# A change to a kernel

A Trainium2 kernel in raw Bass for eight cores. Each change is traced through the code before it is run; then its result is given, and at the end why.

## The inputs

From the reference program:

~~~python
kernel_name = 'mk_seq_preln_d1_jaxref_1024_4bc8af'
~~~

The reference program's inputs, by name, type and shape, before any split over the cores:

~~~text
L0_attn_x: float32 [4, 4096, 1024]
L0_attn_Wq: float32 [1024, 1024]
L0_attn_bq: float32 [1024]
L0_attn_Wk: float32 [1024, 1024]
L0_attn_bk: float32 [1024]
L0_attn_Wv: float32 [1024, 1024]
L0_attn_bv: float32 [1024]
L0_attn_Wo: float32 [1024, 1024]
L0_attn_bo: float32 [1024]
L0_ffn_wqkv: float32 [2, 1024, 1536]
L0_ffn_q_scale: float32 [2, 64]
L0_ffn_k_scale: float32 [2, 64]
L0_ffn_wo: float32 [2, 512, 1024]
L0_ffn_ln_g: float32 [2, 1024]
L0_ffn_ln_b: float32 [2, 1024]
L0_ffn_w1: float32 [2, 1024, 5460]
L0_ffn_b1: float32 [2, 5460]
L0_ffn_w2: float32 [2, 2730, 1024]
L0_ffn_b2: float32 [2, 1024]
~~~

## The kernel

This version passes the check below. Parts that the changes do not touch are left out, as marked.

~~~python
import numpy as np
import ml_dtypes
import contextlib
import dataclasses
import concourse.bass as bass
import concourse.mybir as mybir
from concourse.bass_utils import run_bass_kernel_spmd
# ... lines 8 to 13 stand in the diff
B, T, DIM = 4, 4096, 1024
HEADS, HD = 8, 64
HID = 2730
NJ = 22
NEG = -30000.0
TINY = 1e-24
# ... lines 20 to 26 left out
GW = 384
NG = 6
RING = 1152
# ... lines 30 to 32 left out
def kcol(u):
    return (u - 128) % RING
# ... lines 35 to 69 left out
KVG = [KvGroup(0, 0, 128, 0, 0), KvGroup(0, 128, 384, 4, 0)]
# ... lines 71 to 73 left out
KV0 = [2, 9]
TILES = []
# ... lines 76 to 82 left out
NT = len(TILES)
GT = [[k for k in range(NT) if TILES[k].l == f // NG and TILES[k].g == f % NG] for f in range(2 * NG)]
GN = [sum(TILES[k].m for k in ks) for ks in GT]
def kv_jobs(kg):
    G = KVG[kg]
    return [(1, p) for p in range(4)] + ([(0, p) for p in range(4)] if G.qn else [])
QK0, V0 = [0], [0]
# ... lines 90 to 95 left out
W2N0 = [sum(2 * len(GT[k]) for k in range(f)) for f in range(2 * NG + 1)]
W2OF = {(W2N[_n][1], W2N[_n][2]): _n for _n in range(len(W2N))}
class Order:
    def __init__(self):
        self.steps, self.by, self.turn, self.count = [], {}, dict(a=0, t=0, v=0, b0=0, b1=0), {}
    def put(self, kind, **at):
        s = Step(kind, **at)
        s.n = self.count.get(kind, 0)
# ... lines 104 to 110 stand in the diff
            s.v = self.turn["v"] - 1
        for b in holds:
            if b == "a":
                s.a = self.turn[b]
            elif b == "t":
                s.t = self.turn[b]
            elif b == "v":
                s.v = self.turn[b]
            elif b == "b0":
                s.b0 = self.turn[b]
            else:
                s.b1 = self.turn[b]
            self.turn[b] += 1
        self.steps.append(s)
        self.by[kind, s.n] = s
def outer_part(o):
# ... lines 127 to 145 left out
    for i in range(NWT + 7):
# ... lines 147 to 163 left out
        if i < NWT:
            o.put("os", i=i)
            o.put("oe", i=i)
        if 0 <= i - 3 < NWT:
            o.put("ox2", i=i - 3)
        if i % 2 == 1 and i // 2 < 8:
            o.put("w1c", l=0, i=i // 2)
# ... lines 171 to 210 stand in the diff
        out += [("xtl", dict(l=0)), ("wx", dict(l=0)), ("wold", dict(l=1))]
    if f == 2 * NG - 1:
        out += [("xtl", dict(l=1)), ("wx", dict(l=1))]
    if f == NG:
        out += [("w2ld", dict(l=1)), ("b2ld", dict(l=1))]
# ... lines 216 to 223 stand in the diff
    lo, hi = (W2N0[f], W2N0[f + 1]) if f >= 0 else (0, 0)
# ... lines 225 to 245 stand in the diff
                    out.append(("rx", dict(i=n + 2)))
                out.append(("w2", dict(l=l, g=f, i=n, h=W2N[n][2], j0=j0, j1=j1)))
            else:
                out.append(("wp", dict(l=l, i=n, h=W2N[n][2], j0=j0, j1=j1)))
            if j1 == NJ:
                out.append(("we", dict(l=l, i=n)))
                out.append(("st", dict(l=l, i=n)))
# ... lines 253 to 260 stand in the diff
        goal, half = len(parts) * (k + 1) // slots, len(parts) * (2 * k + 1) // (2 * slots)
# ... lines 262 to 276 stand in the diff
            out.append(("T", dict(i=units[k - 2][0], h=units[k - 2][1])))
        ffn(goal)
# ... lines 279 to 287 stand in the diff
                    later.setdefault(k + 2, []).append(("ln", dict(i=at)))
                    later.setdefault(k + 3, []).append(("l2", dict(i=at, g=nxt)))
                    if f >= 0 and at == GT[nxt][0]:
                        later.setdefault(k + 1, []).append(("rl", dict(i=hi - 1)))
        out += later.get(k, [])
    return out, started
# ... lines 294 to 309 stand in the diff
        part, left = b_part(f)
        for kind, at in part:
            o.put(kind, **at)
    o.put("end")
    return o
ORDER = whole_order()
STEPS, BY = ORDER.steps, ORDER.by
# ... lines 317 to 348 left out
    sc = base[None, :] ** power[:, None]
    dup = lambda a: np.concatenate([a, a], axis=1)
    cos, sin, sc = dup(np.cos(fr)), dup(np.sin(fr)), dup(sc)
    sign = np.where(np.arange(HD) < 32, -1.0, 1.0)[None, :]
    tabs = [8.0 * cos * sc, 8.0 * sin * sc * sign, cos / sc, sin / sc * sign]
    return np.stack([np.tile(a.T, (2, 1)) for a in tabs], axis=1).astype(bfloat16)
def _masks(t0):
    r, c = np.arange(128)[:, None], np.arange(640)[None, :]
    out = []
    for i in range(5):
        bad = (c < r) | (c > r + 512) | (t0 + 128 * i + c < 0)
# ... lines 360 to 365 stand in the diff
    ra, rb = (64 - first) % 64 or 64, 128 if first == 0 else (64 - first) + 64
    c = np.arange(64)
    rows = np.zeros((NWT, 3, 16, 64), np.float32)
    for i in range(NWT):
        lo = t0 + 128 * i
# ... lines 371 to 378 left out
    left = np.stack([np.ones(128), np.ones(128), r < ra, r < rb]).astype(bfloat16)
# ... lines 380 to 394 left out
def _prep_core(inp, b, s):
# ... lines 396 to 400 left out
    xs = np.zeros((NXT * 128, DIM), np.float32)
    xs[tok >= 0] = x[tok[tok >= 0]]
    cols = lambda a: np.ascontiguousarray(np.asarray(a).reshape(-1, 128).T)
    left, rows = _outer_mask_rows(t0)
    masks, mini = _masks(t0 + 0)
# ... lines 406 to 418 stand in the diff
        "rot": _rotary_tables(win),
        "zero": np.zeros((128, 512), np.float32),
        "zerob": np.zeros((128, 8, 125), bfloat16),
# ... lines 422 to 428 left out
    for l in range(2):
# ... lines 430 to 435 left out
        w1, b1 = np.asarray(inp["L0_ffn_w1"][l]), np.asarray(inp["L0_ffn_b1"][l])
# ... lines 437 to 448 left out
def build_program():
    nc = bass.Bass("TRN2", target_bir_lowering=False)
    es = contextlib.ExitStack()
    def din(name, shape, dt=F32):
        return nc.dram_tensor(name, list(shape), dt, kind="ExternalInput").ap()
# ... lines 454 to 462 stand in the diff
    orows_d = din("orows", [NWT, 3, DIM], BF16)
    rot_d = din("rot", [128, 4, WIN], BF16)
    zero_d = din("zero", [128, 512])
    zerob_d = din("zerob", [128, 8, 125], BF16)
    fw_d = [din(nm, [128, 8, DIM]) for nm in ("wk", "wv", "wqT", "wout")]
# ... lines 468 to 477 left out
    out_d = nc.dram_tensor("out", [NOWN, DIM], F32, kind="ExternalOutput").ap()
    def dsp(name, shape, dt=F32):
        return nc.dram_tensor(name, list(shape), dt, kind="Internal").ap()
# ... lines 481 to 487 left out
    def sem(name):
        return es.enter_context(nc.semaphore(name))
    with es:
# ... lines 491 to 499 stand in the diff
        eps = sbt("epsb", [128, 1], F32)
        qk = [sbt(f"qkb{l}", [128, 2], F32) for l in range(2)]
        lgb = [sbt(f"lgbb{l}", [128, 16], F32) for l in range(2)]
        b1 = [sbt(f"b1b{l}", [128, 44], F32) for l in range(2)]
# ... lines 504 to 507 left out
        wo = sbt("wob", [128, 4096], BF16)
# ... lines 509 to 517 left out
        e2 = contextlib.ExitStack()
        fw = [sbt(nm, [128, 8 * DIM], BF16, e2) for nm in ("wkb", "wvb", "wqTb", "woutb")]
# ... lines 520 to 527 stand in the diff
        e2 = contextlib.ExitStack()
        x2r = [sbt(f"x2r{i}", [128, DIM], F32, e2) for i in range(8)]
        se = [sbt(f"se{i}", [128, DIM], F32, e2) for i in range(2)]
        po = [sbt(f"po{i}", [128, DIM], BF16, e2) for i in range(3)]
# ... lines 532 to 539 left out
        kr = sbt("kring", [128, 4 * RING], BF16)
        vr = sbt("vring", [128, 9 * 512], BF16)
        qb = sbt("qb", [128, 4 * 388], BF16)
        rot = sbt("rotb", [128, 4 * GW], BF16)
# ... lines 544 to 553 stand in the diff
        xin = [sbt(f"xin{i}", [128, DIM], F32) for i in range(2)]
        hn = sbt("hn", [128, DIM], BF16)
# ... lines 556 to 567 left out
        ptb = es.enter_context(nc.psum_tensor("pt", [128, 1024], BF16))[:]
        pv = es.enter_context(nc.psum_tensor("pv", [128, 512], F32))[:]
        ptf, pvb = ptb.bitcast(F32), pv.bitcast(BF16)
        pab = [pa[i].bitcast(BF16) for i in range(2)]
        full_a, free_a = [sem("full_a0"), sem("full_a1")], [sem("free_a0"), sem("free_a1")]
        full_t, free_t = sem("full_t"), sem("free_t")
        full_v, free_v = sem("full_v"), sem("free_v")
        full_b = [sem("full_b0"), sem("full_b1")]
        free_b = [sem("free_b0"), sem("free_b1")]
        s_c0, s_c1, s_zf = sem("const_first"), sem("const"), sem("zero_fill")
        s_x = [sem(f"x_in{i}") for i in range(6)]
        s_fw = [sem(f"fold_w{i}") for i in range(4)]
        s_mk = [sem(f"mask_rows{i}") for i in range(6)]
        s_xo = [sem(f"xo_in{i}") for i in range(8)]
        s_x2s = [sem(f"x2_out{i}") for i in range(8)]
        s_xfs = [sem(f"xf_out{i}") for i in range(3)]
        s_arow = sem("bias_row")
        s_xts = [sem(f"xT_out{i}") for i in range(2)]
        s_w1c = [sem(f"w1_cast{i}") for i in range(8)]
        s_w1c1 = sem("w1_cast_second")
        s_wq, s_wo, s_w2, s_b2 = sem("wqkv_in"), sem("wo_in"), sem("w2_in"), sem("b2_in")
        s_w1 = [sem(f"w1_in{i}") for i in range(RW1)]
        s_w2c, s_w2b = sem("w2_cast_second"), sem("w2_in_second")
        s_xtl, s_tw, s_tail = sem("tail_in"), sem("tail_add"), sem("tail_out")
        s_xT, s_rot = sem("xT_in"), sem("rot_in")
        s_xin = [sem(f"xin_in{i}") for i in range(2)]
        s_ms = [sem(f"mid_out{i}") for i in range(2)]
        s_rl = [sem(f"rs_in{i}") for i in range(4)]
        s_x2l = [sem(f"x2_in{i}") for i in range(2)]
        s_rst = [sem(f"rs_out{i}") for i in range(4)]
        s_x1s = [sem(f"x1T_out{i}") for i in range(2)]
        s_init = sem("init")
        s_st, s_ln, s_rstd, s_xn, s_pi = (sem(nm) for nm in ("x_stat", "x_ln", "x_rstd", "x_norm", "x_sum"))
        s_sumd, s_suma = sem("summ_dve"), sem("summ_act")
        s_ra, s_oe, s_on = sem("xo_bias"), sem("o_exp"), sem("o_norm")
# ... lines 603 to 619 stand in the diff
        def sync_program(sy):
            sy.dma_start(out=ident, in_=ident_d).then_inc(s_c0, 16)
            sy.dma_start(out=xr[0], in_=xs_d[0]).then_inc(s_x[0], 16)
            sy.dma_start(out=ind, in_=ind_d).then_inc(s_c0, 16)
            for s in STEPS:
                k, i, n, l = s.kind, s.i, s.n, s.l
                if k == "x":
# ... lines 627 to 629 left out
                    if j < NXT:
                        if j >= 6:
# ... lines 632 to 638 stand in the diff
                            sy.dma_start(out=dst, in_=src).then_inc(s_c1, 16)
                        sy.dma_start(out=xT_d[0][:, :, 0:1].rearrange("c p u -> p c u"),
# ... lines 641 to 659 left out
                elif k == "b2ld":
                    if l == 1:
                        sy.wait_ge(s_rad, W2N0[NG])
                    sy.dma_start(out=b2b, in_=b2_d[l][0:1, :].partition_broadcast(128)).then_inc(s_b2, 16)
                elif k == "w1l":
                    if i >= RW1:
                        sy.wait_ge(full_b[1], BY["w1", i - RW1].b1 + 1)
# ... lines 667 to 672 left out
                elif k == "kvl":
                    G = KVG[s.g]
# ... lines 675 to 681 left out
                    if l == 1:
                        for q in range(2):
                            last = [m for m in range(2 * 19) if m % 2 == q
# ... lines 685 to 694 left out
                elif k == "xl":
# ... lines 696 to 705 left out
                    src, r0 = xf_d if X.l == 0 else x1_d, own(X.q0)
# ... lines 707 to 714 left out
                elif k == "xtl":
# ... lines 716 to 720 left out
                    src = xf_d if l == 0 else x1_d
# ... lines 722 to 754 left out
        def gpsimd_program(gp):
            gp.memset(eps, EPS)
            gp.memset(tiny, TINY).then_inc(s_init, 1)
            for s in STEPS:
# ... lines 759 to 844 left out
                elif k == "st":
# ... lines 846 to 848 left out
                    dst = x1_d if X.l == 0 else out_d
# ... lines 850 to 861 left out
        def tensor_program(t):
            t.wait_ge(s_c0, 16 * N_C0)
            for s in STEPS:
                k, i, n, l = s.kind, s.i, s.n, s.l
                ps, a = slot_a(s.a)
                if k == "x":
                    t.wait_ge(s_xn, i + 1)
                    if i < NWT:
                        dst, full, free, turn = ((ptb, full_t, free_t, s.t) if i % 2 == 0 else
# ... lines 871 to 947 left out
                elif k == "ox2":
                    t.wait_ge(free_t, BY["ot", i].t + 1)
# ... lines 950 to 958 left out
                elif k == "oy":
                    t.wait_ge(s_oc, i + 1)
                    t.wait_ge(free_v, s.v)
                    for c in range(8):
                        mm = t.transpose(pvb[:, 128 * c:128 * c + 128], xfb[i % 2][:, 128 * c:128 * c + 128], ident)
                    mm.then_inc(full_v, 1)
                elif k == "kq":
                    G = KVG[s.g]
                    off, w = (0, G.wd) if s.h else (G.wd - G.qn, G.qn)
                    f0 = 128 * i + (512 if s.h else 0)
                    if n == QK0[s.g]:
                        t.wait_ge(s_xT, 32 * (s.g + 1))
                        t.wait_ge(s_wq, 16 * (G.l + 1))
                    t.wait_ge(free_a[s.a % 2], a)
                    for c in range(8):
                        mm = t.matmul(ps[:, 0:w], wqkv[:, 1536 * c + f0:1536 * c + f0 + 128],
                                      xTb[:, GW * c + off:GW * c + off + w], start=(c == 0), stop=(c == 7))
# ... lines 976 to 988 stand in the diff
                                      wqkv[:, 1536 * c + 1024:1536 * c + 1536], start=(c == 0), stop=(c == 7))
                    mm.then_inc(full_a[s.a % 2], 1)
                elif k == "S":
# ... lines 992 to 998 stand in the diff
                        kc += RING * (h // 2)
                        t.matmul(ps[0:X.m, p:p + w], qb[ro:ro + 64, q0:q0 + X.m], kr[ro:ro + 64, kc:kc + w],
# ... lines 1001 to 1005 left out
                elif k == "T":
                    X = TILES[i]
                    t.wait_ge(s_nrm, n + 1)
                    t.wait_ge(free_t, s.t)
# ... lines 1010 to 1012 left out
                    mm.then_inc(full_t, 1)
                elif k == "A":
                    X, h = TILES[i], s.h
                    ro = 64 * (h % 2)
                    t.wait_ge(free_t, BY["T", n].t + 1)
                    if h == 0:
                        for q, no in enumerate(v_last(X.l, X.g)):
                            t.wait_ge(free_a[q], no)
                        t.wait_ge(free_v, s.v)
# ... lines 1022 to 1072 left out
                elif k in ("w2", "wp"):
# ... lines 1074 to 1076 left out
                    if k == "w2" and i == W2N0[f]:
                        t.wait_ge(free_b[1], BY["w1", NJ * f + NJ - 1].b1 + 1)
                        t.wait_ge(s_w2b if l else s_w2, 32)
                    if k == "w2":
                        t.wait_ge(free_b[hf], s.b1 if hf else s.b0)
# ... lines 1082 to 1097 left out
        def scalar_program(sc):
            def rstd(st, m, ln_sem, ln_no, done):
                sc.activation(out=st[0:m, 2:3], in_=st[0:m, 1:2], func=AF.Ln, bias=eps[0:m, :]).then_inc(ln_sem, 1)
                sc.wait_ge(ln_sem, ln_no)
                sc.activation(out=st[0:m, 3:4], in_=st[0:m, 2:3], func=AF.Exp, scale=-0.5).then_inc(done, 1)
            sc.preload_act_table_set("natural_log_exp_and_others")
            sc.wait_ge(s_init, 1)
            gelu_set = False
# ... lines 1106 to 1112 stand in the diff
                    sc.preload_act_table_set("gelu_and_others")
                    gelu_set = True
                if k == "x":
                    sc.wait_ge(s_st, i + 1)
                    rstd(sta[:, 4 * (i % 4):4 * (i % 4) + 4], 128, s_ln, i + 1, s_rstd)
                elif k == "xe":
                    X = BY["x", i]
                    if i % 2 == 0:
                        sc.wait_ge(full_t, X.t + 1)
                        sc.copy(out=xnT[i], in_=ptb).then_inc(free_t, 1)
                    else:
                        sc.wait_ge(full_v, X.v + 1)
                        sc.copy(out=xnT[i], in_=pvb).then_inc(free_v, 1)
                elif k == "f_sum":
                    sc.wait_ge(s_pi, NXT)
                    sc.copy(out=summ[:, 512:1024], in_=pg[0:64, 512:1024]).then_inc(s_suma, 1)
                elif k == "f_v":
                    sc.wait_ge(s_c1, 16 * N_C1)
                    sc.wait_ge(full_a[s.a % 2], a + 1)
                    for p in range(8):
                        for hh in (0, 64):
                            ev = sc.activation(out=VTb[hh:hh + 64, 128 * p + hh:128 * p + hh + 64],
                                               in_=ps[hh:hh + 64, 64 * p:64 * p + 64], func=AF.Identity,
                                               bias=bvf[hh:hh + 64, p:p + 1])
                    ev.then_inc(free_a[s.a % 2], 1)
                elif k in ("f_a", "f_b") and i % 2 == 0:
                    sc.wait_ge(full_a[s.a % 2], a + 1)
                    dst = Aw if k == "f_a" else Bw
# ... lines 1141 to 1143 left out
                elif k == "oe":
                    S = BY["os", i].a
                    sc.wait_ge(free_a[S % 2], S // 2 + 1)
                    if i >= 3:
                        sc.wait_ge(full_t, BY["ot", i - 3].t + 1)
                    sc.activation(out=po[i % 3], in_=se[i % 2], func=AF.Exp).then_inc(s_oe, 1)
                elif k == "ot":
                    sc.wait_ge(full_t, s.t + 1)
                    if i >= 2:
                        sc.wait_ge(full_b[1], BY["ox2", i - 2].b1 + 1)
                    sc.copy(out=pto[i % 2], in_=ptb).then_inc(free_t, 1)
# ... lines 1155 to 1157 left out
                elif k == "oc":
                    sc.wait_ge(s_oap, i + 1)
                    if i >= 2:
                        sc.wait_ge(full_v, BY["oy", i - 2].v + 1)
                    sc.copy(out=xfb[i % 2], in_=xff[i % 3]).then_inc(s_oc, 1)
                elif k == "oy":
                    sc.wait_ge(full_v, s.v + 1)
                    if i >= 2:
                        sc.wait_ge(s_xts[i % 2], 16 * (i // 2))
                    sc.copy(out=xfT[i % 2], in_=pvb).then_inc(free_v, 1)
                elif k == "kq":
                    G = KVG[s.g]
# ... lines 1170 to 1190 stand in the diff
                    sc.copy(out=vr[:, v0:v0 + 512], in_=ps[:, 0:512]).then_inc(free_a[s.a % 2], 1)
                elif k == "S":
                    X = TILES[i]
                    m, w = X.m, 128 * X.nk
                    sc.wait_ge(s_mx, n + 1)
                    if n >= 3:
                        sc.wait_ge(full_t, BY["T", n - 3].t + 1)
                    sc.activation(out=pr[n % 3][0:m, 0:w], in_=ps[0:m, 0:w], func=AF.Exp,
                                  bias=ng[0:m, n % 4:n % 4 + 1],
                                  accum_out=ng[0:m, 4 + n % 4:5 + n % 4]).then_inc(free_a[s.a % 2], 1)
                elif k == "C" and n % 2 == 0:
                    X = TILES[i]
                    sc.wait_ge(full_t, BY["T", n].t + 1)
                    if n >= 2:
                        which, no = av_done(n - 2)
                        sc.wait_ge(full_v if which else s_av, no)
                    pick = lambda tt: tt.rearrange("p (j q) -> p j q", q=128)[:, 0:X.nk, 0:X.m]
                    sc.copy(out=pick(pT[0]), in_=pick(ptb)).then_inc(free_t, 1)
# ... lines 1209 to 1212 left out
                elif k == "w1":
                    w = GN[s.g]
                    sc.wait_ge(full_b[0], s.b0 + 1)
                    if n >= 2:
                        sc.wait_ge(free_b[1], BY["w1", n - 2].b1 + 1)
                    sc.activation(out=gl[n % 2][:, 0:w], in_=pg[:, 0:w], func=AF.Gelu,
                                  bias=b1[l][:, i:i + 1]).then_inc(free_b[0], 1)
                elif k == "xc":
                    f, at, hf = W2N[i]
                    m, W = TILES[at].m, BY["w2", i]
                    sc.wait_ge(free_b[hf], (W.b1 if hf else W.b0) + 1)
# ... lines 1224 to 1227 left out
                elif k == "xt":
                    f, at, hf = W2N[i]
                    m = TILES[at].m
                    sc.wait_ge(full_a[s.a % 2], a + 1)
                    if i >= 2:
# ... lines 1233 to 1238 stand in the diff
                v.bn_stats(out=bst[0:m, 6:12], in_=second)
                v.drain()
                v.bn_aggr(out=st[0:m, 0:2], in_=bst[0:m, 0:12].rearrange("p (k s) -> p k s", k=2)).then_inc(done, 1)
# ... lines 1242 to 1245 left out
            for s in STEPS:
# ... lines 1247 to 1256 left out
                elif k == "xa":
# ... lines 1258 to 1261 left out
                    v.tensor_scalar(out=xn[i % 4], in0=xr[i % 6], scalar1=st[:, 0:1], scalar2=st[:, 3:4],
                                    op0=OP.subtract, op1=OP.mult).then_inc(s_xn, 1)
                elif k == "f_sum":
                    v.wait_ge(s_pi, NXT)
                    v.tensor_copy(out=summ[:, 0:512], in_=pg[0:64, 0:512]).then_inc(s_sumd, 1)
# ... lines 1267 to 1284 left out
                elif k in ("f_a", "f_b") and i % 2 == 1:
                    v.wait_ge(full_a[s.a % 2], a + 1)
                    dst = Aw if k == "f_a" else Bw
# ... lines 1288 to 1290 left out
                elif k == "os":
                    nm = nmo[:, 64 * (i % 2):64 * (i % 2) + 16]
# ... lines 1293 to 1322 left out
                elif k == "ox2":
                    v.wait_ge(s_ra, i + 1)
                    x = x2r[i % 8]
                    for hf in range(2):
                        v.wait_ge(full_b[hf], (s.b1 if hf else s.b0) + 1)
                        v.tensor_tensor(out=x[:, 512 * hf:512 * hf + 512], in0=pg[:, 512 * hf:512 * hf + 512],
                                        in1=x[:, 512 * hf:512 * hf + 512], op=OP.add).then_inc(free_b[hf], 1)
                    v.drain()
# ... lines 1331 to 1333 left out
                elif k == "kr":
                    J, G = BY["kq", n], KVG[s.g]
                    off, w = (0, G.wd) if s.h else (G.wd - G.qn, G.qn)
# ... lines 1337 to 1358 stand in the diff
                    v.wait_ge(full_a[s.a % 2], a + 1)
                    v.tensor_reduce(out=ng[0:m, n % 4:n % 4 + 1], in_=ps[0:m, 0:w], axis=AX, op=OP.max,
                                    negate=True).then_inc(s_mx, 1)
                elif k == "N":
# ... lines 1363 to 1365 left out
                    S = BY["S", n].a
                    v.wait_ge(free_a[S % 2], S // 2 + 1)
                    v.reciprocal(out=rz, in_=ng[0:m, 4 + n % 4:5 + n % 4])
                    v.drain()
                    v.tensor_scalar(out=pr[n % 3][0:m, 0:w], in0=pr[n % 3][0:m, 0:w], scalar1=rz, scalar2=None,
                                    op0=OP.mult).then_inc(s_nrm, 1)
                elif k == "C" and n % 2 == 1:
                    X = TILES[i]
                    v.wait_ge(full_t, BY["T", n].t + 1)
                    if n >= 2:
                        which, no = av_done(n - 2)
# ... lines 1377 to 1383 stand in the diff
                        old = BY["wo", n - 1].a
                        v.wait_ge(full_a[old % 2], old // 2 + 1)
                    oc = oT.rearrange("p (j u) -> p j u", u=OTW)
# ... lines 1387 to 1390 left out
                    v.tensor_copy(out=oc[:, :, 1 + X.qc:1 + X.qc + X.m],
                                  in_=pv.rearrange("p (j q) -> p j q", q=128)[:, :, 0:X.m]).then_inc(free_v, 1)
                elif k == "wm":
# ... lines 1394 to 1397 left out
                    v.tensor_tensor(out=xin[i % 2][0:X.m, :], in0=pw[0:X.m, :], in1=xin[i % 2][0:X.m, :],
                                    op=OP.add).then_inc(free_a[W.a % 2], 1)
                elif k == "wx":
                    v.wait_ge(full_a[s.a % 2], a + 1)
                    v.wait_ge(s_xtl, 16 * (l + 1))
                    v.tensor_tensor(out=xtl, in0=ps[0:1, 0:512], in1=xtl, op=OP.add).then_inc(s_tw, 1)
# ... lines 1404 to 1422 left out
                elif k == "l2":
                    X = TILES[i]
                    qc = X.qc
# ... lines 1426 to 1468 left out
~~~

## The check

Each version is built for the chip and then run in the instruction-level simulator with its race detector on. The run must end, and the outputs must be finite and agree with the reference within bounds. A version can fail by a data race, a semaphore race, a deadlock, NaN or inf, wrong values, a read of memory that it has not written, or a refusal by the build. The simulator fills memory that was never written with NaN and refuses most reads of bytes that still belong to an earlier tile.

## Change 1, to the kernel above

~~~diff
--- before.py
+++ after.py
@@ -8,6 +8,7 @@
 from concourse.alu_op_type import AluOpType as OP
 F32 = mybir.dt.float32
 BF16 = mybir.dt.bfloat16
+I32 = mybir.dt.int32
 AF = mybir.ActivationFunctionType
 AX = mybir.AxisListType.X
 bfloat16 = ml_dtypes.bfloat16
@@ -104,7 +105,8 @@
         self.count[kind] = s.n + 1
         holds = {"x": ("t" if s.i % 2 == 0 else "v",) if s.i < NWT else (), "f_tr": ("t",), "f_k": ("a",),
                  "f_v": ("a",), "f_r": ("a",), "f_a": ("a",), "f_b": ("a",), "os": ("a",), "ot": ("t",),
-                 "ox2": ("b0", "b1"), "oy": ("v",), "kq": ("a",), "kr": ("t", "v"), "vp": ("a",), "S": ("a",),
+                 "ox2": ("b0", "b1"), "oy": ("v",), "kq": ("a",), "kn": ("v",),
+                 "kr": ("t", "v") if s.n == QK0[s.g] else ("v",), "vp": ("a",), "S": ("a",),
                  "T": ("t",), "A": ("v",) if s.h == 0 else (), "wo": ("a",), "l2": ("a",), "w1": ("b0", "b1"),
                  "w2": ("b0",) if s.h == 0 else ("b1",), "xt": ("a",), "wx": ("a",)}.get(kind, ())
         if kind == "A" and s.h > 0:
@@ -171,40 +173,38 @@
     o.put("ph", i=0)
 def kv_groups_of(f):
     return [0, 1, 2] if f == 0 else [8, 9] if f == 6 else [f + 2] if f < 6 else [f + 3]
-def kv_part(f):
-    out, jobs, vps = [], [], []
-    for kg in kv_groups_of(f):
-        jobs.append([("kq", dict(g=kg, h=h, i=p)) for h, p in kv_jobs(kg)])
-        vps.append([("vp", dict(g=kg, i=i)) for i in range(KVG[kg].wd // 128)])
-    for js, vs in zip(jobs, vps):
-        if f == 0 or len(out) > 0:
-            out.append([("kvl", dict(g=js[0][1]["g"]))])
-        for k in range(len(js) + 1):
-            piece = [js[k]] if k < len(js) else [vs.pop(0)]
-            if k > 0:
-                piece.append(("kr", js[k - 1][1]))
-            out.append(piece)
-            if k in (3, 5) and len(vs) > 1:
-                out.append([vs.pop(0)])
-        out += [[v] for v in vs]
+def kv_beats(f):
+    out = []
+    for c, g in enumerate(kv_groups_of(f)):
+        js, nv = kv_jobs(g), KVG[g].wd // 128
+        at = [dict(g=g, h=h, i=p) for h, p in js]
+        small = KVG[g].wd == 128
+        beats = [[("kvl", dict(g=g))]] if f == 0 or c > 0 else []
+        if small:
+            beats.append([("vp", dict(g=g, i=0)), ("kq", at[0]), ("kq", at[1])])
+            for j in range(0, len(js), 2):
+                beats.append([("kr", at[j]), ("kr", at[j + 1])] + [("kq", at[q]) for q in (j + 2, j + 3) if q < len(js)])
+        else:
+            beats += [[("vp", dict(g=g, i=0))], [("kq", at[0])], [("vp", dict(g=g, i=1))], [("vp", dict(g=g, i=2))],
+                      [("kq", at[1]), ("kr", at[0])]]
+            beats += [[("kq", at[j]), ("kr", at[j - 1])] for j in range(2, len(js))] + [[("kr", at[-1])]]
+        beats += [[("kx", dict(g=g, i=q))] for q in range(5)]
+        beats += [[("kn", at[j]), ("kn", at[j + 1])] for j in range(0, len(js), 2)]
+        out += beats
     return out
 def a_part(f, left):
-    out = []
+    out, beats = [], []
     if f < 2 * NG:
-        tail = []
-        if f >= 0:
-            at = GT[f][-1]
-            tail = {0: [("wm", dict(i=at))], 2: [("l1", dict(i=at))], 4: [("ln", dict(i=at))],
-                    5: [("l2", dict(i=at, g=f))]}
-            if at + 1 < NT:
-                tail[1] = [("xl", dict(i=at + 1))]
-            tail.setdefault(1, []).extend([(k, dict(i=n)) for n in left for k in ("xc", "xt")])
-        pieces = kv_part(f + 1) if f + 1 < 2 * NG else []
-        for k in range(max(len(pieces), 6)):
-            if k < len(pieces):
-                out += pieces[k]
-            if f >= 0:
-                out += tail.get(k, [])
+        beats = kv_beats(f + 1) if f + 1 < 2 * NG else []
+        at = GT[f][-1]
+        tail = [[], [("wm", dict(i=at))] + ([("xl", dict(i=at + 1))] if at + 1 < NT else []), [("l1", dict(i=at))],
+                [("ln", dict(i=at)), ("l2", dict(i=at, g=f))], []]
+        for q in range(5):
+            if q == 3 and beats:
+                out += tail[q][:1] + beats.pop(0) + tail[q][1:]
+                continue
+            out += beats.pop(0) if beats else []
+            out += tail[q]
     if f == NG - 2:
         out.append(("wqld", dict(l=1)))
     if f == NG - 1:
@@ -216,8 +216,19 @@
     for j in range(NJ):
         n = NJ * f + j
         out.append(("w1", dict(l=f // NG, g=f, i=j)))
+        if j in (1, 3) and left:
+            out += [("xc" if j == 1 else "xt", dict(i=q)) for q in left]
+        out += beats.pop(0) if beats else []
         if n + RW1 < 2 * NG * NJ:
             out.append(("w1l", dict(l=(n + RW1) // NJ // NG, i=n + RW1)))
+        if j == 12:
+            lo = W2N0[f]
+            out += [("rl", dict(i=lo + q)) for q in range(4)]
+            if f >= NG:
+                out += [("rx", dict(i=lo)), ("rx", dict(i=lo + 1))]
+            out.append(("ra", dict(i=lo)))
+    for beat in beats:
+        out += beat
     return out
 def b_part(f):
     l, nxt = f // NG, f + 1
@@ -225,21 +236,17 @@
     units = [(k, h) for k in GT[nxt] for h in range(HEADS)] if nxt < 2 * NG else []
     slots = len(units) + 3 if units else 2 * (hi - lo)
     parts = [(n, j) for n in range(lo, hi) for j in range(NJ)]
-    out, later, at_part, started = [], {}, 0, []
+    out, first, later, at_part, started = [], {}, {}, 0, []
     if 0 <= nxt + 1 < 2 * NG:
         out.append(("kvl", dict(g=kv_groups_of(nxt + 1)[0])))
-    if f >= 0:
-        for n in (lo, lo + 1):
-            out += [("rl", dict(i=n))] + ([("rx", dict(i=n))] if l else [])
-        out.append(("ra", dict(i=lo)))
     def ffn(upto):
         nonlocal at_part
         while at_part < upto:
             n, j0 = parts[at_part]
             j1 = min(NJ, j0 + upto - at_part)
             if j0 == 0:
-                if n + 2 < hi and not (n + 2 == hi - 1 and units):
-                    out.append(("rl", dict(i=n + 2)))
+                if lo + 4 <= n + 3 < hi and not (n + 3 == hi - 1 and units):
+                    out.append(("rl", dict(i=n + 3)))
                 if n + 1 < hi:
                     out.append(("ra", dict(i=n + 1)))
                 if n + 2 < hi and l:
@@ -253,8 +260,6 @@
                 if l == 0:
                     started.append(n)
             at_part += j1 - j0
-    def cast(n):
-        return [("xc", dict(i=n)), ("xt", dict(i=n))]
     if nxt == 0:
         out.append(("xl", dict(i=0)))
     for k in range(slots):
@@ -262,15 +267,18 @@
         if 0 <= f < NG and k in (2, 10, 18) and 3 * f + k // 8 < 16:
             q = 3 * f + k // 8
             out.append(("w1c", dict(l=1, i=q)) if q < 8 else ("w2c", dict(l=1, i=q - 8)))
+        if 0 <= k - 3 < len(units):
+            out.append(("C", dict(i=units[k - 3][0], h=units[k - 3][1])))
         if 0 <= k - 2 < len(units):
             out.append(("N", dict(i=units[k - 2][0], h=units[k - 2][1])))
-        if 0 <= k - 3 < len(units):
-            out.append(("C", dict(i=units[k - 3][0], h=units[k - 3][1])))
         if k < len(units):
             out.append(("S", dict(i=units[k][0], h=units[k][1])))
         ffn(half)
+        out += first.get(k, [])
         if started and started[0] < parts[min(at_part, len(parts) - 1)][0]:
-            out += cast(started.pop(0))
+            n = started.pop(0)
+            out.append(("xc", dict(i=n)))
+            later.setdefault(min(k + 1, slots - 1), []).append(("xt", dict(i=n)))
         if 0 <= k - 3 < len(units):
             out.append(("A", dict(i=units[k - 3][0], h=units[k - 3][1])))
         if 0 <= k - 2 < len(units):
@@ -279,9 +287,11 @@
         if 0 <= k - 3 < len(units):
             at, h = units[k - 3]
             if h == HEADS - 1:
-                out.append(("wo", dict(i=at)))
-                if at != GT[nxt][-1]:
-                    out.append(("wm", dict(i=at)))
+                out.append(("ov", dict(i=at)))
+                if at == GT[nxt][-1]:
+                    out.append(("wo", dict(i=at)))
+                else:
+                    first[k + 1] = [("wo", dict(i=at)), ("wm", dict(i=at))]
                     if at + 1 < NT:
                         later.setdefault(k + 1, []).append(("xl", dict(i=at + 1)))
                     later.setdefault(k + 1, []).append(("l1", dict(i=at)))
@@ -294,16 +304,17 @@
 def whole_order():
     o = Order()
     outer_part(o)
-    for piece in kv_part(0):
+    for piece in kv_beats(0):
         for kind, at in piece:
             o.put(kind, **at)
     o.put("b2ld", l=0)
-    o.put("w2ld", l=0)
     for n in range(RW1):
         o.put("w1l", l=0, i=n)
     part, left = b_part(-1)
     for kind, at in part:
         o.put(kind, **at)
+        if kind == "wm" and at["i"] == 0:
+            o.put("w2ld", l=0)
     for f in range(2 * NG):
         for kind, at in a_part(f, left):
             o.put(kind, **at)
@@ -360,6 +371,7 @@
         out.append(np.where(bad, NEG, 0.0))
     q, k = U0 + np.arange(4)[:, None], 384 + np.arange(128)[None, :]
     mini = np.where((k > q) | (t0 + k < 0), NEG, 0.0)
+    out[4] = np.concatenate([out[4][:, 0:128], out[4][:, 512:640]], axis=1)
     return np.concatenate(out, axis=1).astype(bfloat16), mini.astype(bfloat16)
 def _outer_mask_rows(t0):
     first = t0 % 64
@@ -406,13 +418,19 @@
     ii = np.arange(128)
     swap = np.zeros((128, 128), np.float32)
     swap[ii, (ii // 64) * 64 + (ii % 64 + 32) % 64] = 1.0
+    sel, spread = np.zeros((128, 8, 48), bfloat16), np.zeros((48, 8, 128), bfloat16)
+    for j in range(8):
+        for hh in range(2):
+            for r in (2 * j + hh, 32 + 2 * j + hh):
+                sel[64 * hh:64 * hh + 64, j, r] = 1.0
+                spread[r, j, 64 * hh:64 * hh + 64] = 1.0
     zc = np.ones((128, 1), np.float32)
     zc[U0 - 1 - 384, 0] = float(s)
     d = {
         "xs": xs.reshape(NXT, 128, DIM),
         "ind": _summary_columns(tok),
         "ident": np.eye(128, dtype=bfloat16),
-        "blk1": (ii[:, None] // 64 == ii[None, :] // 64).astype(bfloat16),
+        "sel": sel, "spread": spread,
         "swap": swap.astype(bfloat16),
         "masks": masks, "mini": mini, "zc": zc,
         "oleft": left, "orows": rows,
@@ -454,9 +472,10 @@
     xs_d = din("xs", [NXT, 128, DIM])
     ind_d = din("ind", [128, NXT * 64], BF16)
     ident_d = din("ident", [128, 128], BF16)
-    blk1_d = din("blk1", [128, 128], BF16)
+    sel_d = din("sel", [128, 8, 48], BF16)
+    spread_d = din("spread", [48, 8, 128], BF16)
     swap_d = din("swap", [128, 128], BF16)
-    masks_d = din("masks", [128, 3200], BF16)
+    masks_d = din("masks", [128, 2816], BF16)
     mini_d = din("mini", [4, 128], BF16)
     zc_d = din("zc", [128, 1])
     oleft_d = din("oleft", [4, 128], BF16)
@@ -491,9 +510,10 @@
         def sbt(name, shape, dt, at=es):
             return at.enter_context(nc.sbuf_tensor(name, list(shape), dt))[:]
         ident = sbt("identb", [128, 128], BF16)
-        blk1 = sbt("blk1b", [128, 128], BF16)
+        sel = sbt("selb", [128, 384], BF16)
+        spread = sbt("spreadb", [48, 1024], BF16)
         swapm = sbt("swapb", [128, 128], BF16)
-        maskt = sbt("maskt", [128, 3200], BF16)
+        maskt = sbt("maskt", [128, 2816], BF16)
         minit = sbt("minit", [4, 128], BF16)
         zc = sbt("zcb", [128, 1], F32)
         tiny = sbt("tiny", [128, 1], F32)
@@ -520,8 +540,8 @@
         ind = sbt("indb", [128, NXT * 64], BF16, e2)
         bqf, bkf, bvf = (sbt(nm, [128, 8], F32, e2) for nm in ("bqf", "bkf", "bvf"))
         bqb = sbt("bqb", [128, 8], BF16, e2)
-        summ = sbt("summ", [64, DIM], BF16, e2)
-        sumT = sbt("sumT", [128, 512], BF16, e2)
+        summ = ind[0:64, 512:512 + DIM]
+        sumT = ind[:, 0:512]
         KTb = sbt("KTb", [128, DIM], BF16, e2)
         VTb = sbt("VTb", [128, DIM], BF16, e2)
         e2.close()
@@ -544,10 +564,12 @@
         xTb = sbt("xTb", [128, 8 * GW], BF16)
         sq = [sbt(f"sq{i}", [128, GW], BF16) for i in range(2)]
         raw = [sbt(f"raw{i}", [128, GW], BF16) for i in range(2)]
-        t1 = [sbt(f"t1{i}", [128, GW], BF16) for i in range(2)]
+        rhl = sbt("rhl", [48, GW], BF16)
         t2 = [sbt(f"t2{i}", [128, GW], BF16) for i in range(2)]
-        rn = [sbt(f"rn{i}", [128, GW], F32) for i in range(2)]
-        pr = [sbt(f"pr{i}", [128, 640], BF16) for i in range(3)]
+        nx, ny = (sbt(nm, [48, GW], F32) for nm in ("nx", "ny"))
+        prs = sbt("pr", [128, 1920], BF16)
+        pr = [prs[:, 640 * i:640 * i + 640] for i in range(3)]
+        na, nb = (prs.bitcast(F32)[0:48, GW * i:GW * i + GW] for i in range(2))
         pT = [sbt(f"pT{i}", [128, 640], BF16) for i in range(2)]
         ng = sbt("ng", [128, 12], F32)
         oT = sbt("oT", [128, 4 * OTW], BF16)
@@ -603,17 +625,17 @@
         s_ost, s_oln, s_ors, s_oap, s_ozc, s_oc = (sem(nm) for nm in (
             "o_stat", "o_ln", "o_rstd", "o_apply", "o_edge", "o_cast"))
         s_ph = sem("phase")
-        s_kd, s_rnd = sem("k_done"), sem("rn_done")
+        s_kd, s_kx = sem("k_rotated"), sem("k_roots")
         s_mx, s_nrm, s_av = sem("s_max"), sem("s_norm"), sem("av_done")
         s_lst, s_lln, s_lrs, s_lap = (sem(nm) for nm in ("h_stat", "h_ln", "h_rstd", "h_apply"))
         s_rad0, s_rad, s_xc = sem("rs_b2"), sem("rs_add"), sem("x1_cast")
         def slot_a(a):
             return pa[a % 2], a // 2
-        N_C0, N_C1 = 2, 16
+        N_C0, N_C1 = 2, 17
         def mask_of(tile, p, w):
             if tile.mask == 5:
                 return minit[0:4, p:p + w]
-            lo = 640 * tile.mask + tile.mc + p
+            lo = 640 * tile.mask + (tile.mc + p if tile.mask < 4 else p // 4)
             return maskt[:, lo:lo + w]
         def own(u):
             return u - U0
@@ -632,7 +654,8 @@
                             sy.wait_ge(s_xn, j - 5)
                         sy.dma_start(out=xr[j % 6], in_=xs_d[j]).then_inc(s_x[j % 6], 16)
                     if i == 8:
-                        for dst, src in ((blk1, blk1_d), (swapm, swap_d), (maskt, masks_d), (minit, mini_d), (zc, zc_d),
+                        for dst, src in ((sel.rearrange("p (j r) -> p j r", j=8), sel_d),
+                                         (spread.rearrange("p (j r) -> p j r", j=8), spread_d), (swapm, swap_d), (maskt, masks_d), (minit, mini_d), (zc, zc_d),
                                          (oleft, oleft_d), (qk[0], qk_d[0]), (qk[1], qk_d[1]), (lgb[0], lgb_d[0]),
                                          (lgb[1], lgb_d[1]), (b1[0], b1_d[0]), (b1[1], b1_d[1]), (bqf, bq_d),
                                          (bkf, bk_d), (bvf, bv_d), (bob, bo_d[0:1, :].partition_broadcast(128))):
@@ -976,13 +999,28 @@
                     mm.then_inc(full_a[s.a % 2], 1)
                 elif k == "kr":
                     J, G = BY["kq", n], KVG[s.g]
-                    w = G.wd if s.h else G.qn
+                    off, w = (0, G.wd) if s.h else (G.wd - G.qn, G.qn)
+                    j, last = 4 * (1 - s.h) + i, n == QK0[s.g + 1] - 1
                     t.wait_ge(free_a[J.a % 2], J.a // 2 + 1)
-                    t.wait_ge(free_t, s.t)
-                    t.matmul(ptf[:, 0:w], blk1, sq[n % 2][:, 0:w], start=True, stop=True).then_inc(full_t, 1)
+                    if n == QK0[s.g]:
+                        t.wait_ge(free_t, s.t)
+                    mm = t.matmul(ptf[0:48, off:off + w], sel[:, 48 * j:48 * j + 48], sq[n % 2][:, 0:w],
+                                  start=(n == QK0[s.g]), stop=last)
+                    if last:
+                        mm.then_inc(full_t, 1)
                     t.wait_ge(free_v, s.v)
                     t.matmul(pv[:, 0:w], swapm, raw[n % 2][:, 0:w], start=True, stop=True).then_inc(full_v, 1)
+                elif k == "kn":
+                    G = KVG[s.g]
+                    off, w = (0, G.wd) if s.h else (G.wd - G.qn, G.qn)
+                    j = 4 * (1 - s.h) + i
+                    t.wait_ge(s_kx, 5 * s.g + 5)
+                    t.wait_ge(free_v, s.v)
+                    t.matmul(pv[:, 0:w], spread[:, 128 * j:128 * j + 128], rhl[:, off:off + w], start=True,
+                             stop=True).then_inc(full_v, 1)
                 elif k == "vp":
+                    t.wait_ge(s_xT, 32 * (s.g + 1))
+                    t.wait_ge(s_wq, 16 * (KVG[s.g].l + 1))
                     t.wait_ge(free_a[s.a % 2], a)
                     for c in range(8):
                         mm = t.matmul(ps[:, 0:512], xTb[:, GW * c + 128 * i:GW * c + 128 * i + 128],
@@ -992,7 +1030,7 @@
                     X, h = TILES[i], s.h
                     ro = 64 * (h % 2)
                     if h == 0:
-                        t.wait_ge(s_kd, QK0[KV0[X.l] + X.g + 1])
+                        t.wait_ge(free_v, BY["kn", QK0[KV0[X.l] + X.g + 1] - 1].v + 1)
                     t.wait_ge(free_a[s.a % 2], a)
                     q0 = 388 * (h // 2) + (X.qc if X.m == 128 else 0)
                     for p, kc, w in key_pieces(X):
@@ -1106,7 +1144,7 @@
             for s in STEPS:
                 k, i, n, l = s.kind, s.i, s.n, s.l
                 ps, a = slot_a(s.a)
-                if gelu_set and k in ("kr", "S", "l1"):
+                if gelu_set and k in ("S", "l1"):
                     sc.preload_act_table_set("natural_log_exp_and_others")
                     gelu_set = False
                 if not gelu_set and k == "w1":
@@ -1170,21 +1208,11 @@
                     w = G.wd if s.h else G.qn
                     sc.wait_ge(full_a[s.a % 2], a + 1)
                     if n >= 2:
-                        sc.wait_ge(full_t, BY["kr", n - 2].t + 1)
+                        sc.wait_ge(full_v, BY["kr", n - 2].v + 1)
                         sc.wait_ge(s_kd, n - 1)
                     sc.activation(out=sq[n % 2][:, 0:w], in_=ps[:, 0:w], func=AF.Square)
                     sc.activation(out=raw[n % 2][:, 0:w], in_=ps[:, 0:w], func=AF.Identity,
                                   scale=qk[G.l][:, s.h:s.h + 1]).then_inc(free_a[s.a % 2], 1)
-                elif k == "kr":
-                    G = KVG[s.g]
-                    w = G.wd if s.h else G.qn
-                    sc.wait_ge(full_t, s.t + 1)
-                    if n >= 2:
-                        sc.wait_ge(s_kd, n - 1)
-                    sc.activation(out=rn[n % 2][:, 0:w], in_=ptf[:, 0:w], func=AF.Ln, bias=tiny).then_inc(free_t, 1)
-                    sc.wait_ge(free_t, s.t + 1)
-                    sc.activation(out=rn[n % 2][:, 0:w], in_=rn[n % 2][:, 0:w], func=AF.Exp,
-                                  scale=-0.5).then_inc(s_rnd, 1)
                 elif k == "vp":
                     sc.wait_ge(full_a[s.a % 2], a + 1)
                     v0 = 512 * vslot(KVG[s.g].u0 + 128 * i)
@@ -1233,6 +1261,13 @@
                         sc.wait_ge(s_x1s[i % 2], 16 * (i // 2))
                     pick = lambda tt: tt.rearrange("p (c u) -> p c u", u=128)[:, 0:4, 0:m]
                     sc.copy(out=pick(x1t[i % 2]), in_=pick(pab[s.a % 2])).then_inc(free_a[s.a % 2], 1)
+        def kq_home(s):
+            G = KVG[s.g]
+            if s.h:
+                kc = RING * s.i + kcol(G.u0)
+                return kr[:, kc:kc + G.wd]
+            qc = 388 * s.i + (G.qc if G.qn == GW else 0)
+            return qb[:, qc:qc + G.qn]
         def vector_program(v):
             def stats(first, second, st, done, m=128):
                 v.bn_stats(out=bst[0:m, 0:6], in_=first)
@@ -1337,22 +1372,48 @@
                     c0, s0 = GW * (2 if s.h else 0) + off, GW * (3 if s.h else 1) + off
                     if n == QK0[s.g]:
                         v.wait_ge(s_rot, 16 * (s.g + 1))
-                    A, Bt = t1[n % 2][:, 0:w], t2[n % 2][:, 0:w]
+                    A, Bt = kq_home(s), t2[n % 2][:, 0:w]
                     v.wait_ge(free_a[J.a % 2], J.a // 2 + 1)
                     v.tensor_tensor(out=A, in0=raw[n % 2][:, 0:w], in1=rot[:, c0:c0 + w], op=OP.mult)
                     v.wait_ge(full_v, s.v + 1)
                     v.tensor_tensor(out=Bt, in0=pv[:, 0:w], in1=rot[:, s0:s0 + w], op=OP.mult).then_inc(free_v, 1)
                     v.drain()
-                    v.tensor_tensor(out=A, in0=A, in1=Bt, op=OP.add)
-                    v.wait_ge(s_rnd, n + 1)
-                    v.drain()
-                    if s.h:
-                        kc = RING * i + kcol(G.u0)
-                        dst = kr[:, kc:kc + w]
+                    v.tensor_tensor(out=A, in0=A, in1=Bt, op=OP.add).then_inc(s_kd, 1)
+                elif k == "kx":
+                    w = KVG[s.g].wd
+                    x, y, p, q = nx[:, 0:w], ny[:, 0:w], na[:, 0:w], nb[:, 0:w]
+                    if i == 0:
+                        if s.g > 0:
+                            v.wait_ge(s_kx, 5 * s.g)
+                        t = BY["kr", QK0[s.g]].t
+                        v.wait_ge(full_t, t + 1)
+                        v.tensor_scalar(out=x, in0=ptf[0:48, 0:w], scalar1=TINY, scalar2=None,
+                                        op0=OP.add).then_inc(free_t, 1)
+                        v.wait_ge(free_t, t + 1)
+                        v.tensor_scalar(out=y.bitcast(I32), in0=x.bitcast(I32), scalar1=-0.5, scalar2=1597463007.0,
+                                        op0=OP.mult, op1=OP.add).then_inc(s_kx, 1)
+                    elif i < 4:
+                        v.wait_ge(s_kx, 5 * s.g + i)
+                        v.scalar_tensor_tensor(out=p, in0=y, scalar=-0.5, in1=x, op0=OP.mult, op1=OP.mult)
+                        v.drain()
+                        v.tensor_tensor(out=q, in0=p, in1=y, op=OP.mult)
+                        v.drain()
+                        v.scalar_tensor_tensor(out=y, in0=q, scalar=1.5, in1=y, op0=OP.add,
+                                               op1=OP.mult).then_inc(s_kx, 1)
                     else:
-                        qc = 388 * i + (G.qc if G.qn == GW else 0)
-                        dst = qb[:, qc:qc + w]
-                    v.tensor_tensor(out=dst, in0=A, in1=rn[n % 2][:, 0:w], op=OP.mult).then_inc(s_kd, 1)
+                        v.wait_ge(s_kx, 5 * s.g + 4)
+                        if s.g > 0:
+                            v.wait_ge(full_v, BY["kn", QK0[s.g] - 1].v + 1)
+                        v.tensor_copy(out=rhl[:, 0:w], in_=y)
+                        v.drain()
+                        v.tensor_tensor(out=rhl[32:48, 0:w], in0=y[32:48, :], in1=rhl[32:48, 0:w],
+                                        op=OP.subtract).then_inc(s_kx, 1)
+                elif k == "kn":
+                    w = KVG[s.g].wd if s.h else KVG[s.g].qn
+                    home = kq_home(s)
+                    v.wait_ge(full_v, s.v + 1)
+                    v.wait_ge(s_kd, n + 1)
+                    v.tensor_tensor(out=home, in0=pv[:, 0:w], in1=home, op=OP.mult).then_inc(free_v, 1)
                 elif k == "S":
                     X = TILES[i]
                     m, w = X.m, 128 * X.nk
@@ -1377,7 +1438,7 @@
                         v.wait_ge(full_v if which else s_av, no)
                     pick = lambda tt: tt.rearrange("p (j q) -> p j q", q=128)[:, 0:X.nk, 0:X.m]
                     v.tensor_copy(out=pick(pT[1]), in_=pick(ptb)).then_inc(free_t, 1)
-                elif k == "wo":
+                elif k == "ov":
                     X, V = TILES[i], BY["A", HEADS * i]
                     v.wait_ge(full_v, V.v + 1)
                     if n > 0:
~~~

### Trace

1. Hunks in order.
- I32 is added. `holds`: `kn` takes `v`; `kr` takes `t` only at a group's first job, and `v` always.
- `kv_part` becomes `kv_beats`; `a_part` runs five beats beside the tail (`wm`, `xl`, `l1`, `ln`, `l2`) and the rest in the `w1` loop or after it, with `xc`/`xt`, `rl`, `rx`, `ra` moved.
- `b_part`: `rl` distance 3, C before N, `xt` one slot later, `ov` split from `wo`. `w2ld` moves after `wm` 0.
- Mask 4 shrinks to 256 columns; `sel`/`spread` replace `blk1`; N_C1 is 17.
- `summ`/`sumT` alias `ind`; `na`/`nb` alias `pr`; `rhl`, `nx`, `ny` are new; `t1`, `rn` go.
- PE `kr` accumulates in `ptf`; `kn` spreads the roots. ACT loses `kr`. DVE gains `kx`, `kn`; `s_rnd` becomes `s_kx`.

2. Constants. The old list had 16 DMAs (blk1, swap, maskt, minit, zc, oleft, two each of qk, lgb, b1, three biases, bob). Two replace one, so 17 agrees. Mask width is 4*640 + 256 = 2816. For mask 4, `p // 4` sends p = 0 to 0 and p = 512 to 128. The mask calls are left out, so their p and w stay open. Interior columns 128..511 of that mask are zero unless the position is negative.

3. Accumulation in `ptf`. The first `kr` of a group has `start=True` on rows 0..47 and, being an h=1 job, covers all `wd` columns. Later jobs add, each `sel` slice being zero outside its rows. The q job of group 1 uses columns 380..383, inside 384. One `t` turn, one `full_t` at `last`, one `free_t` from `kx` 0: the counts agree. No T lies among the beats. Only the first matmul clears the bits, as the Trainium skill's PSUM page requires of an accumulation group.

4. Root arithmetic. Can unused rows give inf? Rows without a selector hold 1e-24, whose root is about 1e12; `spread` is zero there, so the product is 0. The magic constant rounds to fp32 within 64, and three Newton steps absorb it. `s_kx` rises 1+3+1 = 5 per group, matching waits 5g+1 to 5g+5. `y[32:48]` and `rhl[32:48]` share a start quadrant. This is finite and legal.

5. Aliases. Does `na` overwrite `pr` while PE still reads it? The last unit's n is odd (eight heads per tile), so DVE's C waits for `full_t` of that T before any `kx`. PE finishes in order, so earlier T reads are done. Afterwards PE's first S waits on the last `kn`, then DVE's S and `s_mx` precede ACT's write. Ordered. `summ` is written after `s_pi` reaches NXT, when `ind` has been consumed.

6. `kq_home` is now written at the start of `kr`. DVE's last S reduce has already waited for PE's last S, so old ring and q reads are finished. New S tiles wait on `free_v` of the last `kn`. That closes.

7. `ov`: it waits `full_v` of A, and for n > 0 `full_a` of `wo` n-1, which precedes it in order. `wo` at k+1 precedes its `wm`. The waits inside `kvl` and `wqld`, which must now cover a `kq` later than the last `vp`, are left out.

8. Slot `a` across the end of `b_part`. Two slots alternate. The last tile's `wo` takes turn A, and its slot is freed only by DVE's `wm` (`.then_inc(free_a[W.a % 2], 1)`), now in the next `a_part` at tail position 1. Ordinary 384-wide group: beat 0 is `vp` (A+1), beat 1 is `kq` 0 (A+2), then `wm`. The PE blocks at `kq` 0 on the slot of `wo`, DVE has only `wm` next, and things move. The first `kr` comes at beat 4. It closes for this group.

9. The same question for a small group in first place. `kv_groups_of(6)` is [8, 9], and `a_part(5)` calls `kv_beats(6)`. For c = 0 and f = 6 no `kvl` beat is put. Is group 8 128 wide? Its row is left out, but `mini` covers keys `384 + np.arange(128)` for the four-row tile, `zc` counts from 384, and the zero fill of transposed columns, `zerob`, is 125 wide. A 128-column group ending at 512 fits all three, a 384-wide one would need about 380 zero columns. The small branch applies.

10. Its beats. Beat 0: `vp` 0, `kq` 0, `kq` 1. Beat 1: `kr` 0, `kr` 1, `kq` 2, `kq` 3. The loop emits beat 0, empty tail[0], beat 1, and only then tail[1] with `wm`.

Turns after the last `wo` in `b_part(4)`: with 24 units, 27 slots and 6*22 = 132 parts, piece lo+4 ends at 110, reached at k = 22 (goal 112). Its `xc` is put at k = 23 and its `xt` at 24. Piece lo+5 ends at k = 26 and goes to `left`. So no `xt` follows `wo`, and the turns are `wo` A, `vp` A+1, `kq` 0 A+2, `kq` 1 A+3.

11. Following each queue.
- PE: `vp` runs. `kq` 0 does `t.wait_ge(free_a[s.a % 2], a)` with a = A//2 + 1, which counts the free of `wo`, so it waits for `wm`.
- ACT: `vp` is copied; then `kq` 0 waits for `full_a` from that blocked matmul.
- DVE: after `ov`, the next step is `kr` 0: `v.wait_ge(free_a[J.a % 2], J.a // 2 + 1)`, that is A//2 + 2, which needs ACT's `kq` 0.
- `wm` stands behind `kr` 0 and `kr` 1 on DVE.

Could anything else free that slot? Only one increment belongs to each turn, and turn A's is in `wm`. The cycle is `wm` behind `kr` 0, behind ACT `kq` 0, behind PE `kq` 0, behind `wm`. Had an `xt` followed `wo`, `vp` would have hit the same slot with the same result.

12. Do earlier parts avoid it? Groups 0, 1, 2 run in `whole_order` before any `wo`. `a_part(0)` to `a_part(4)` have one group each, f + 3, which by the pattern is 384 wide. The stall is first met in `a_part(5)`, on every schedule, since each queue keeps program order.

13. Weighing. Numerics, aliases and counts close; the unprinted `kvl`, `wqld` and mask lines remain only possible faults. The cycle at the layer boundary is certain once group 8 is 128 wide, which the printed shapes indicate. The forecast is a hang.

Verdict before the run: it deadlocks (chance of passing: 9 in 100).

### Result

The version deadlocked.

~~~text
DeadlockException: Deadlock detected!
simulate(): machine quiescent with 5 timeline(s) still parked — deadlock:
  Core 0: ACT waits for PE, PE waits for ACT.
  Core 0: ACT is stuck at I-22224 (EventSemaphore, just before kernel.py:1213): full_a0 (Sem100) is 172 and must be >= 173. PE I-11901 (Matmult, kernel.py:997) would add 1, but comes 8 instructions after I-11893, where PE is stuck; 136 more instructions would add to it.
  Core 0: PE is stuck at I-11893 (EventSemaphore, just before kernel.py:997): free_a0 (Sem102) is 171 and must be >= 172. ACT I-22228 (Activation, kernel.py:1214) would add 1, but comes 4 instructions after I-22224, where ACT is stuck; 137 more instructions would add to it.
  Core 0: DVE is stuck at I-27540 (EventSemaphore, just before kernel.py:1377): free_a0 (Sem102) is 171 and must be >= 173. ACT I-22228 (Activation, kernel.py:1214) would add 1, but comes 4 instructions after I-22224, where ACT is stuck; 137 more instructions would add to it.
  Core 0: SP is stuck at I-817 (EventSemaphore, just before kernel.py:695): full_b1 (Sem109) is 148 and must be >= 149. PE I-12032 (Matmult, kernel.py:1108) would add 1, but comes 139 instructions after I-11893, where PE is stuck; 175 more instructions would add to it.
  Core 0: PL is stuck at I-2188 (EventSemaphore, just before kernel.py:846): free_a0 (Sem102) is 171 and must be >= 172. ACT I-22228 (Activation, kernel.py:1214) would add 1, but comes 4 instructions after I-22224, where ACT is stuck; 137 more instructions would add to it.
~~~

## Trying a fix

Step 11 found it. PE at kernel.py:997 is `kq` 0, needing `free_a0` 172, the increment `wm` owes for `wo`; DVE at 1377 is `kr` 0, needing 173 ahead of that `wm`. ACT lacks `full_a0` 173. The small group's first beat must end before the `kq` pair.

~~~diff
--- before.py
+++ after.py
@@ -182,5 +182,5 @@
         beats = [[("kvl", dict(g=g))]] if f == 0 or c > 0 else []
         if small:
-            beats.append([("vp", dict(g=g, i=0)), ("kq", at[0]), ("kq", at[1])])
+            beats += [[("vp", dict(g=g, i=0))], [("kq", at[0]), ("kq", at[1])]]
             for j in range(0, len(js), 2):
                 beats.append([("kr", at[j]), ("kr", at[j + 1])] + [("kq", at[q]) for q in (j + 2, j + 3) if q < len(js)])
~~~

Tail position 1 now puts `wm` after the `kq` pair and before `kr` 0, so DVE frees the slot of `wo` and PE goes on. Group 0 keeps its order; ordinary groups are untouched. One more beat falls after the `w1` loop, still before the next `S`. The unprinted waits of `kvl` and `wx` in layer 1, the mask pieces and the values were not all tested by the failed run, so a hidden second fault is the main risk. Chance of passing: 73 in 100.

The patched version passed the check.

The pass confirms the cycle and the order `kq` pair, `wm`, `kr` 0; the patched version was not run on a chip. The patch cures the fault. It gives up having `vp` and the `kq` pair in one beat and moves the later beats of `a_part(5)` on by one. Moving `wm` into the empty `tail[0]` would also put it before `kr` 0.

## Why change 1 failed

Each queue runs in program order, and each turn of a slot has one freeing increment. So the step that gives it must stand, on its engine, ahead of any step that waits through other engines on the slot's next holder. The rule comes from the code's own waits and increments.

Before the change `a_part` emitted `pieces[0]`, which for group 8 was `kq` 0 alone, then `wm`, and the first `kr` only in the next piece. A chip would hang too, since these waits are in the instruction streams.

The trace in hindsight. Steps 8 to 11 decided it. Step 9 inferred the width of group 8 from `mini`, `zc` and `zerob`, since its row is left out; the stall, and its cure by an edit to the small branch alone, agree with that. Step 7 left the `kvl` and `wqld` waits open and step 2 the mask calls; the patched version keeps those lines, so its pass settles them for the simulator. One detail of step 10 is false: at k = 22 `half` is already 132*45//54 = 110, so the `xc` of lo+4 is put at k = 22 and its `xt` at 23, not at 23 and 24; that no `xt` follows `wo` still holds. In step 4 the value of about 1e12 is the inverse root of 1e-24, not its root; the product with zero is still 0.

To carry over. When work is interleaved into a fixed per-engine order over slots that are used in turn, check for each variant of the interleaved group, the smallest first, that the step which frees a slot stands on its engine before any step that waits, through other engines, on that slot's next holder.
